# A change to a kernel

A Trainium2 kernel in raw Bass. Each change is traced through the code before it is run; then its result is given, and at the end why.

## The inputs

From the reference program:

~~~python
kernel_name = 'mk_macaron_d1_jaxref_r8_4b6b0a'
~~~

The reference program's inputs, by name, type and shape:

~~~text
L0_attn_x: float32 [1, 2048, 256]
L0_attn_w_project: float32 [768, 256]
L0_attn_w_out: float32 [256, 256]
L0_ffn_gate_W_packed: int32 [2048, 128]
L0_ffn_gate_scales: float32 [2048, 8]
L0_ffn_up_W_packed: int32 [2048, 128]
L0_ffn_up_scales: float32 [2048, 8]
L0_ffn_down_W_packed: int32 [256, 1024]
L0_ffn_down_scales: float32 [256, 64]
~~~

## The kernel

This version passes the check below. Parts that the changes do not touch are left out, as marked.

~~~python
import concourse.bass as bass
from concourse import mybir
from contextlib import ExitStack
def macaron_block(nc, x, w_project, w_out, gate_packed, gate_scales, up_packed, up_scales,
                  down_packed, down_scales, out):
    f32, f16, i32 = mybir.dt.float32, mybir.dt.float16, mybir.dt.int32
    ALU, ACT, AX = mybir.AluOpType, mybir.ActivationFunctionType, mybir.AxisListType
    P = 128
    T, D = x.shape[1], x.shape[2]
    F = gate_packed.shape[0]
    BLK = D // gate_scales.shape[1]
    HEADS, HD = 16, D // 16
    TT = T // P
    CT = 512
    NCH = T // CT
    TPC = CT // P
    NT = F // P
    KT = D // P
    NJ = NT // 2
    EPS = 1e-5
    GH = 4
    NG = HEADS // GH
    NPAIR = HEADS // 2
    BIG = 30000.0
    MSCALE = 256.0
    EXP_SCALE = float(HD) ** -0.5
    X_POW, W_POW, P_POW, V_POW = 11, 12, 14, 6
    I_POW = -8
    FP4_POW = 14
    ctx = ExitStack()
    with ctx:
        def sb(name, shape, dt):
            return ctx.enter_context(nc.sbuf_tensor(name, shape, dt))
        def sem(name):
            return ctx.enter_context(nc.semaphore(name))
        xres = sb("xres", [P, TT * D], f32)
        yn = sb("yn", [P, TPC, D], f32)
        xT = sb("xT", [P, 2, KT, CT], f16)
# ... lines 39 to 41 left out
        wp = sb("wp", [P, 2, KT, 3 * D], f16)
        wo = sb("wo", [P, KT, 2 * D], f16)
        v1 = sb("v1", [P, TT, HEADS, HD + 1], f32)
        ident = sb("ident", [P, P], f32)
# ... lines 46 to 59 left out
        s_qk = sb("s_qk", [P, 1], f32)
# ... lines 61 to 66 left out
        minus_half = sb("minus_half", [P, TPC], f32)
        half_sum = sb("half_sum", [P, 2, D], f32)
        m_part = sb("m_part", [P, 2, 2, 16], f32)
        m_neg = sb("m_neg", [P, 2, 16], f32)
        m_rows = sb("m_rows", [16, 2, 2, P], f16)
        att = sb("att", [P, 2, D], f32)
        attT = sb("attT", [P, 2, 2, KT, P], f16)
        recip = sb("recip", [P, 2, HEADS], f32)
        qreg = sb("qreg", [P, NPAIR, T], f16)
        kreg = sb("kreg", [P, NPAIR, T], f16)
        wreg = sb("wreg", [P, 8, CT], f32)
        qflat = qreg[:, :, :].rearrange("p a t -> p (a t)")
        inter = qflat.rearrange("p (s n t) -> p s n t", s=2, n=NT)
        kflat = kreg[:, :, :].rearrange("p a t -> p (a t)").bitcast(i32)
        gate_nat, up_nat, down_nat = (kflat[:, k * 2048:(k + 1) * 2048] for k in range(3))
# ... lines 82 to 87 left out
        prod_ring = wreg[:, 3:6, :]
        qk_flat = wreg[:, :, :].bitcast(f16).rearrange("p a b -> p (a b)")\
            .rearrange("p (r s m t) -> p r s m t", r=2, s=2, m=4)
        oT = qflat.bitcast(f32).rearrange("p (a t) -> p a t", a=NPAIR)
        ps = ctx.enter_context(nc.psum_tensor("ps", [P, 8 * 512], f32))
        def bank(b, n=512, at=0, width=1):
            return ps[:, 512 * b + at:512 * b + at + n]
        s_scales, s_packed = sem("scales_in"), [sem(f"packed_in{k}") for k in range(3)]
        s_proj_in, s_out_in = sem("proj_in"), sem("w_out_in")
        s_x = [sem(f"x_in{k}") for k in range(NCH)]
        s_const = sem("constants")
# ... lines 99 to 104 left out
        s_wt = sem("weights_transposed")
        s_wh, s_wl = sem("weights_high"), sem("weights_low")
        s_stats, s_yn = sem("stats_ready"), sem("normalised")
        s_xt, s_xh, s_xl = sem("x_transposed"), sem("xT_high"), sem("xT_low")
# ... lines 109 to 111 left out
        s_down_done, s_half, s_resid = sem("down_products"), sem("residual_half"), sem("residual_done")
        s_qk_ps, s_v_ps = sem("qk_products"), sem("v_products")
        s_qkh, s_qkl, s_v = sem("qk_high"), sem("qk_low"), sem("v_ready")
        s_stack, s_ones = [sem("stacks_in0"), sem("stacks_in1")], sem("key_ones")
        s_ascore, s_aread = sem("max_scores"), sem("max_scores_read")
        s_mneg = sem("maxima_ready")
        s_mdma = [sem("max_rows_in0"), sem("max_rows_in1")]
        s_score, s_p, s_pv, s_o = sem("scores"), sem("probs"), sem("pv_done"), sem("o_read")
# ... lines 120 to 124 left out
        NPIECE = 4
        groups = [("gate", j) for j in range(NJ)] + [("up", j) for j in range(NJ)] + \
                 [("down", j) for j in range(NJ)] + [("proj", j) for j in range(3)] + [("out", 0)]
        W_BANKS = 4
        LEAD = 3
        steps = [(NG * c + g, c, g, j) for c in range(NCH) for g in range(NG) for j in range(TPC * (c + 1))]
# ... lines 131 to 133 left out
        NGRP = NG * NCH
# ... lines 135 to 152 left out
        plan = {t: [] for t in range(-1, len(steps))}
# ... lines 154 to 160 left out
                plan[max(t, -1)].append(u)
            plan[max(end - 1, -1)].append(("negate", n, None))
            plan[max(end, -1)].append(("rows", n, None))
        in_slots = [(kind, n) for t in sorted(plan) for kind, n, _ in plan[t] if kind != "negate"]
        rows_written = {n: k + 1 for k, (kind, n) in enumerate(in_slots) if kind == "rows"}
        @block.sync
        def _(sp):
            sp.dma_start(sg[:, :, :].rearrange("p (j two) b -> p j (two b)", two=2),
                         gate_scales.rearrange("(j p two) b -> p j (two b)", p=P, two=2)).then_inc(s_scales, 16)
            sp.dma_start(su[:, :, :].rearrange("p (j two) b -> p j (two b)", two=2),
                         up_scales.rearrange("(j p two) b -> p j (two b)", p=P, two=2)).then_inc(s_scales, 16)
            sp.dma_start(sd[:, :, :], down_scales.rearrange("(k p) b -> p k b", p=P)).then_inc(s_scales, 16)
            sp.dma_start(proj_nat.rearrange("p (m d) -> p m d", d=D),
                         w_project.rearrange("(m p) d -> p m d", p=P)).then_inc(s_proj_in, 16)
            sp.dma_start(out_nat.rearrange("p (m d) -> p m d", d=D),
                         w_out.rearrange("(m p) d -> p m d", p=P)).then_inc(s_out_in, 16)
            for k, (dst, src) in enumerate(((gate_nat, gate_packed), (up_nat, up_packed))):
                sp.dma_start(dst.rearrange("p (j r) -> p j r", j=NJ),
                             src.rearrange("(j p two) c -> p j (two c)", p=P, two=2)).then_inc(s_packed[k], 16)
            sp.dma_start(down_nat.rearrange("p (k c) -> p k c", k=KT),
                         down_packed.rearrange("(k p) c -> p k c", p=P)).then_inc(s_packed[2], 16)
            sp.wait_ge(s_ones, 2)
            with sp.Fori(0, NCH // 2) as cc:
                for ring in range(2):
                    sp.wait_ge(s_qkl, cc * 8 + (4 * ring + 4))
                    for h in range(HEADS):
                        half, pair, row = h % 2, h // 2, HD * (h % 8)
                        for reg, tile0, parts in ((kreg, 2, (0, 0, 1)), (qreg, 0, (0, 1, 0))):
                            for k, part in enumerate(parts):
                                r = 64 * half + HD * k
                                sp.dma_start(reg[r:r + HD, pair, bass.ds(cc * (2 * CT) + ring * CT, CT)],
                                             qk_flat[row:row + HD, ring, part, tile0 + h // 8, :])\
                                  .then_inc(s_stack[ring], 16)
            for n in range(NGRP):
                c, g = n // NG, n % NG
                sp.wait_ge(s_aread, rows_written[n])
                for h in range(GH):
                    for part in range(2):
                        r = 64 * (h % 2) + 3 * HD + part
                        sp.dma_start(qreg[r:r + 1, 2 * g + h // 2, CT * c:CT * (c + 1)],
                                     m_rows[TPC * h:TPC * (h + 1), n % 2, part, :]).then_inc(s_mdma[n % 2], 16)
            for c in range(NCH):
                sp.wait_ge(s_resid, 1 + TPC * (NCH + c + 1))
                sp.dma_start(out[0, CT * c:CT * (c + 1), :].rearrange("(n p) d -> p n d", p=P),
                             xres[:, TPC * D * c:TPC * D * (c + 1)].rearrange("p (n d) -> p n d", d=D))\
                  .then_inc(s_store, 16)
            sp.wait_ge(s_store, 16 * NCH)
        def normalise(pool, own, job, chunk):
            pool.wait_ge(s_stats, job + 1)
            own(pool.tensor_scalar(neg_mean[:, :], mv[:, :, 0], -1.0, None, ALU.mult))
            own(pool.tensor_scalar(rstd[:, :], mv[:, :, 1], EPS, 2.0 ** (-2 * X_POW), ALU.add, ALU.mult))
            own(pool.tensor_tensor(rstd[:, :], rstd[:, :], minus_half[:, :], ALU.pow))
            if job:
                pool.wait_ge(s_xt, job)
            for n in range(TPC):
                last = pool.tensor_scalar(yn[:, n, :], xres[:, D * (TPC * chunk + n):D * (TPC * chunk + n + 1)],
                                          neg_mean[:, n:n + 1], rstd[:, n:n + 1], ALU.add, ALU.mult)
            last.then_inc(s_yn, 1)
        @block.gpsimd
        def _(pool):
            step = [0]
            def own(ins):
                ins.then_inc(s_pool, 1)
                step[0] += 1
                pool.wait_ge(s_pool, step[0])
            own(pool.memset(ident[:, :], 0.0))
            pool.affine_select(out=ident[:, :], in_=ident[:, :], compare_op=ALU.not_equal, fill=1.0,
                               base=0, pattern=[[-1, P]], channel_multiplier=1).then_inc(s_const, 1)
            own(pool.memset(minus_half[:, :], -0.5))
            pool.wait_ge(s_amax, 1)
            pool.partition_all_reduce(amax_all[:, :], amax[:, :], P, bass.bass_isa.ReduceOp.max)\
                .then_inc(s_amax_all, 1)
            normalise(pool, own, 0, 0)
            pool.wait_ge(s_scaled, 1)
            for m in range(3):
                for q in range(NPIECE):
                    n = NPIECE * m + q
                    pool.wait_ge(s_code, n + 1)
                    if n >= 4:
                        pool.wait_ge(s_wt, 2 * (n - 4) + 2)
                    rows = 4 if m < 2 else KT
                    codes = code_pair[n % 2].bitcast(f16).rearrange("p (r j two) -> p r j two", r=rows, two=2)
# ... lines 243 to 254 left out
            for a in range(2):
# ... lines 256 to 260 left out
                last = pool.affine_select(out=tri_b[half, :, :], in_=tri_b[half, :, :], compare_op=ALU.is_gt,
                                          fill=0.0, base=0, pattern=[[-64, 2], [1, P]], channel_multiplier=-1)
            last.then_inc(s_const, 1)
            pool.wait_ge(s_const, 2)
            for job in range(1, 3 * NCH):
                normalise(pool, own, job, job % NCH)
        def group_banks(k):
            kind, j = groups[k]
            src = bank(k % W_BANKS).rearrange("p (k n) -> p k n", k=KT)
            if kind in ("gate", "up", "proj"):
                w = {"gate": wg, "up": wu, "proj": wp}[kind]
                return src, [w[:, s, :, 256 * j:256 * j + 256] for s in range(2)]
            w, a = (wd, 2 * j) if kind == "down" else (wo, 0)
            return src, [w[:, a:a + 2, D * s:D * s + D] for s in range(2)]
        def down_bank(n):
            return bank(4 + n % 2)
        XT_BANKS = ps[:, 6 * 512:8 * 512].rearrange("p (k t) -> p k t", k=KT)
        def copy_o(act, n, t):
            c, g = n // NG, n % NG
            act.wait_ge(s_pv, t)
            act.activation(oT[:, 2 * g:2 * g + 2, CT // 2 * c:CT // 2 * (c + 1)],
                           bank(3).rearrange("p (a t) -> p a t", a=2), ACT.Copy).then_inc(s_o, 1)
        @block.scalar
        def _(act):
            for k in range(NCH):
                act.dma_start(xres[:, TPC * D * k:TPC * D * (k + 1)].rearrange("p (n d) -> p n d", d=D),
                              x[0, CT * k:CT * (k + 1), :].rearrange("(n p) d -> p n d", p=P)).then_inc(s_x[k], 16)
            act.sem_inc(s_gelu, 1)
            for k in range(len(groups)):
                src, (high, _) = group_banks(k)
                act.wait_ge(s_wt, k + 1)
                act.activation(high, src, ACT.Copy).then_inc(s_wh, 1)
            def x_high(job):
                act.wait_ge(s_xt, job + 1)
                act.activation(xT[:, 0, :, :], XT_BANKS, ACT.Copy).then_inc(s_xh, 1)
            def ffn_chunk(cc, job):
                for n in range(NT):
                    act.wait_ge(s_gate, cc * NT + (n + 1))
                    act.wait_ge(s_prod, cc * NT + (1 if n < 3 else n - 1))
                    act.activation(gelu_ring[:, n % 3, :], bank(n % 2), ACT.Gelu_apprx_tanh,
                                   scale=gelu_in[:, 0:1]).then_inc(s_gelu, 1)
                if job is not None:
                    x_high(job)
# ... lines 304 to 306 left out
            ffn_chunk(NCH - 1, NCH)
            for c in range(NCH):
                if c >= 2:
                    act.wait_ge(s_stack[c % 2], 16 * 6 * HEADS)
                for m in range(4):
                    act.wait_ge(s_qk_ps, 4 * c + m + 1)
                    act.activation(qk_flat[:, c % 2, 0, m, :], bank(m), ACT.Copy,
                                   scale=s_qk[:, 0:1]).then_inc(s_qkh, 1)
                for n in range(TPC):
                    act.wait_ge(s_v_ps, TPC * c + n + 1)
                    act.activation(v1[:, TPC * c + n, :, 0:HD],
                                   bank(4 + n % 2, D).rearrange("p (h e) -> p h e", e=HD), ACT.Copy,
                                   scale=2.0 ** (V_POW - X_POW - P_POW)).then_inc(s_v, 1)
                if c < NCH - 1:
                    x_high(NCH + c + 1)
            for ring in range(2):
                act.wait_ge(s_stack[ring], 16 * 6 * HEADS * NCH // 2)
            for t, (n, c, g, j) in enumerate(steps):
                if n and t == first_step[n]:
                    read_o = (n - 1, t)
# ... lines 327 to 329 left out
                for h in range(GH):
                    b = GH * t + h
                    act.wait_ge(s_score, b + 1)
                    if b >= 8:
                        act.wait_ge(s_pv, (b - 8) // GH + 1)
                    act.activation(wreg[:, b % 8, 0:CT - q0], bank(b % 3, CT - q0), ACT.Exp,
                                   scale=EXP_SCALE).then_inc(s_p, 1)
# ... lines 337 to 339 left out
            for i in range(TT):
                act.wait_ge(s_attT, i + 1)
                if i >= 2:
                    act.wait_ge(s_oproj, i - 1)
# ... lines 344 to 350 left out
        def _(dve):
            step = [0]
            def own(ins):
                ins.then_inc(s_dve, 1)
                step[0] += 1
                dve.wait_ge(s_dve, step[0])
# ... lines 357 to 368 left out
            def statistics(chunk, n):
                dve.bn_stats(stats[:, n, :], xres[:, bass.ds(chunk * (TPC * D) + n * D, D)]).then_inc(s_dve, 1)
            def aggregate():
                for n in range(TPC):
                    last = dve.bn_aggr(mv[:, n, :], stats[:, n, :])
                last.then_inc(s_stats, 1)
# ... lines 375 to 398 left out
            def weights_low(k):
                src, (high, low) = group_banks(k)
                dve.wait_ge(s_wh, k + 1)
                dve.tensor_tensor(low, src, high, ALU.subtract).then_inc(s_wl, 1)
# ... lines 403 to 411 left out
                def like(t):
                    return t if m < 2 else t.rearrange("p (k c) -> p k c", k=KT)
# ... lines 414 to 429 left out
            def x_low(job):
                dve.wait_ge(s_xh, job + 1)
                dve.tensor_tensor(xT[:, 1, :, :], XT_BANKS, xT[:, 0, :, :], ALU.subtract).then_inc(s_xl, 1)
            FFN_STEPS = TPC
            def ffn_chunk(cc, c, job, chunk, base):
                def low(n):
                    dve.wait_ge(s_ihigh, cc * NT + (n + 1))
                    dve.tensor_tensor(inter[:, 1, n, :], prod_ring[:, n % 3, :], inter[:, 0, n, :],
                                      ALU.subtract).then_inc(s_inter, 1)
                dve.wait_ge(s_down_done, cc * TPC + 1)
                for n in range(NT):
                    if n >= 3:
                        dve.wait_ge(s_inter, cc * NT + (n - 2))
                    dve.wait_ge(s_up, cc * NT + (n + 1))
                    dve.wait_ge(s_gelu, cc * NT + (n + 2))
                    dve.scalar_tensor_tensor(out=prod_ring[:, n % 3, :], in0=bank(2 + n % 2),
                                             scalar=kappa[:, 0:1], in1=gelu_ring[:, n % 3, :],
                                             op0=ALU.mult, op1=ALU.mult).then_inc(s_prod, 1)
                    if job is not None and n == 4 + TPC:
                        dve.wait_ge(s_dve, base + TPC)
                    if n:
                        low(n - 1)
                    dve.wait_ge(s_prod, cc * NT + (n + 2))
                    dve.tensor_copy(inter[:, 0, n, :], prod_ring[:, n % 3, :]).then_inc(s_ihigh, 1)
                    if job is not None and 4 <= n < 4 + TPC:
                        if n == 4:
                            dve.wait_ge(s_yn, job)
                        statistics(chunk, n - 4)
                    if job is not None and n == 4 + TPC:
                        aggregate()
                low(NT - 1)
                if job is not None:
                    x_low(job)
                for n in range(TPC):
                    dve.wait_ge(s_down_done, cc * TPC + (n + 2))
                    dst = xres[:, bass.ds(c * (TPC * D) + n * D, D)]
                    dve.scalar_tensor_tensor(out=half_sum[:, n % 2, :], in0=down_bank(n)[:, D:2 * D],
                                             scalar=s_down[:, 0:1], in1=dst, op0=ALU.mult,
                                             op1=ALU.add).then_inc(s_half, 1)
                    dve.wait_ge(s_half, cc * TPC + (n + 1))
                    dve.scalar_tensor_tensor(out=dst, in0=down_bank(n)[:, 0:D], scalar=s_down[:, 0:1],
                                             in1=half_sum[:, n % 2, :], op0=ALU.mult,
                                             op1=ALU.add).then_inc(s_resid, 1)
            x_low(0)
            for k in range(1, NCH):
# ... lines 475 to 477 left out
            step[0] += FFN_STEPS * (NCH - 1)
            ffn_chunk(NCH - 1, NCH - 1, NCH, 0, step[0])
            step[0] += FFN_STEPS
            for half in range(2):
                dve.memset(kreg[64 * half + 32:64 * half + 64, :, :], MSCALE).then_inc(s_ones, 1)
            for c in range(NCH):
                for m in range(4):
                    dve.wait_ge(s_qkh, 4 * c + m + 1)
                    dve.scalar_tensor_tensor(out=qk_flat[:, c % 2, 1, m, :], in0=bank(m), scalar=s_qk[:, 0:1],
                                             in1=qk_flat[:, c % 2, 0, m, :], op0=ALU.mult,
                                             op1=ALU.subtract).then_inc(s_qkl, 1)
                if c < NCH - 1:
                    dve.wait_ge(s_yn, NCH + c + 1)
                    for n in range(TPC):
                        statistics(c + 1, n)
                    step[0] += TPC
                    dve.wait_ge(s_dve, step[0])
                    aggregate()
                    x_low(NCH + c + 1)
            dve.wait_ge(s_qkl, 4 * NCH)
            dve.memset(bank(3), 0.0).then_inc(s_o, 1)
            slot = 0
            for t in range(-1, len(steps)):
                for kind, n, unit in plan[t]:
                    c, r = n // NG, n % 2
                    if kind == "negate":
                        dve.wait_ge(s_aread, read)
                        if c < 2:
                            dve.tensor_scalar(m_neg[:, r, :], m_part[:, r, 0, :], -1.0 / MSCALE, None,
                                              ALU.mult).then_inc(s_mneg, 1)
                        else:
                            own(dve.tensor_tensor(m_part[:, r, 0, :], m_part[:, r, 0, :], m_part[:, r, 1, :],
                                                  ALU.max))
                            dve.tensor_scalar(m_neg[:, r, :], m_part[:, r, 0, :], -1.0 / MSCALE, None,
                                              ALU.mult).then_inc(s_mneg, 1)
                        continue
                    at = 4 + 2 * (slot % 2)
                    dve.wait_ge(s_ascore, slot + 1)
                    if kind == "rows":
                        if n >= 2:
                            dve.wait_ge(s_mdma[r], 16 * 2 * GH * (n // 2))
                        own(dve.tensor_copy(m_rows[:, r, 0, :], ps[0:16, 512 * at:512 * at + P]))
                        dve.tensor_tensor(m_rows[:, r, 1, :], ps[0:16, 512 * at:512 * at + P],
                                          m_rows[:, r, 0, :], ALU.subtract).then_inc(s_aread, 1)
                    else:
                        segs, width, (part, q, h, cnt) = unit
                        if cnt == 2:
                            src = ps[:, 512 * at:512 * at + 1024].rearrange("p (a n) -> p a n", a=2)[:, :, 0:width]
                        else:
                            src = ps[:, 512 * at:512 * at + width].rearrange("p (a n) -> p a n", a=1)
                        dst = m_part[:, r, part, TPC * h + q:TPC * (h + cnt - 1) + q + 1:TPC]
                        dve.tensor_reduce(dst, src, AX.X, ALU.max).then_inc(s_aread, 1)
                        read = slot + 1
                    slot += 1
            def o_normalised(i):
                dve.wait_ge(s_onat, i + 1)
                o = bank(i % 2).rearrange("p (h e) -> p h e", e=32)
                own(dve.reciprocal(recip[:, i % 2, :], o[:, :, HD]))
                a = att[:, i % 2, :].rearrange("p (h e) -> p h e", e=HD)
                dve.tensor_tensor(a, o[:, :, 0:HD],
                                  recip[:, i % 2, :].unsqueeze(2).to_broadcast([P, HEADS, HD]), ALU.mult)\
                   .then_inc(s_att, 1)
            def o_low(i):
                dve.wait_ge(s_atth, i + 1)
                dve.tensor_tensor(attT[:, i % 2, 1, :, :], bank(2 + i % 2, D).rearrange("p (k t) -> p k t", k=KT),
                                  attT[:, i % 2, 0, :, :], ALU.subtract).then_inc(s_attl, 1)
            def o_added(i):
                dve.wait_ge(s_oproj, i + 1)
# ... lines 546 to 571 left out
        def _(pe):
# ... lines 573 to 599 left out
            def transpose_x(job):
                pe.wait_ge(s_yn, job + 1)
                for n in range(TPC):
                    v = yn[:, n, :].rearrange("p (j k) -> p j k", k=KT)
                    for kt in range(KT):
                        last = pe.transpose(XT_BANKS[:, kt, P * n:P * n + P], v[:, :, kt], ident[:, :])
                last.then_inc(s_xt, 1)
            def three_passes(dst, w, cols):
                for kt in range(KT):
                    pe.matmul(dst, w[:, 0, kt, cols], xT[:, 0, kt, :], start=(kt == 0), stop=False)
                    pe.matmul(dst, w[:, 0, kt, cols], xT[:, 1, kt, :], start=False, stop=False)
                    last = pe.matmul(dst, w[:, 1, kt, cols], xT[:, 0, kt, :], start=False, stop=(kt == KT - 1))
                return last
            def ffn_chunk(cc, job_here, job):
                pe.wait_ge(s_xl, job_here + 1)
                for n in range(NT):
                    cols = slice(P * n, P * n + P)
                    pe.wait_ge(s_gelu, cc * NT + (1 if n < 2 else n))
                    three_passes(bank(n % 2), wg, cols).then_inc(s_gate, 1)
                    pe.wait_ge(s_prod, cc * NT + (1 if n < 2 else n))
                    three_passes(bank(2 + n % 2), wu, cols).then_inc(s_up, 1)
                if job is not None:
                    transpose_x(job)
                for m in range(TPC):
                    pe.wait_ge(s_resid, cc * TPC + (1 if m < 2 else m))
                    tok = slice(P * m, P * m + P)
                    for n in range(NT):
                        if m == 0:
                            pe.wait_ge(s_inter, cc * NT + (n + 1))
                        pe.matmul(down_bank(m), inter[:, 0, n, tok], wd[:, n, :], start=(n == 0), stop=False)
                        last = pe.matmul(down_bank(m)[:, 0:D], inter[:, 1, n, tok], wd[:, n, 0:D],
                                         start=False, stop=(n == NT - 1))
                    last.then_inc(s_down_done, 1)
            transpose_x(0)
            with pe.Fori(0, NCH - 1) as c:
                ffn_chunk(c, c, c + 1)
            ffn_chunk(NCH - 1, NCH - 1, NCH)
            for c in range(NCH):
                pe.wait_ge(s_xl, NCH + c + 1)
                for m in range(4):
                    if c:
                        pe.wait_ge(s_qkl, 4 * (c - 1) + m + 1)
                    three_passes(bank(m), wp, slice(P * m, P * m + P)).then_inc(s_qk_ps, 1)
                for n in range(TPC):
                    if TPC * c + n >= 2:
                        pe.wait_ge(s_v, TPC * c + n - 1)
                    else:
                        pe.wait_ge(s_resid, 1 + TPC * NCH)
                    dst, tok = bank(4 + n % 2, D), slice(P * n, P * n + P)
                    for kt in range(KT):
                        cols = slice(2 * D, 3 * D)
                        pe.matmul(dst, xT[:, 0, kt, tok], wp[:, 0, kt, cols], start=(kt == 0), stop=False)
                        pe.matmul(dst, xT[:, 0, kt, tok], wp[:, 1, kt, cols], start=False, stop=False)
                        last = pe.matmul(dst, xT[:, 1, kt, tok], wp[:, 0, kt, cols], start=False,
                                         stop=(kt == KT - 1))
                    last.then_inc(s_v_ps, 1)
                if c < NCH - 1:
                    transpose_x(NCH + c + 1)
            slot = [0]
            def maximum_unit(kind, n, unit):
                if kind == "negate":
                    return
                c, g = n // NG, n % NG
                at = 4 + 2 * (slot[0] % 2)
                if slot[0] >= 2:
                    pe.wait_ge(s_aread, slot[0] - 1)
                if kind == "rows":
                    pe.wait_ge(s_mneg, n + 1)
                    last = pe.transpose(ps[0:16, 512 * at:512 * at + P], m_neg[:, n % 2, :], ident[:, :])
                else:
                    for k, (h, i, k0, k1) in enumerate(unit[0]):
                        half, pair = 64 * (h % 2), 2 * g + h // 2
                        for m in range(k0, k1, 512):
                            w = min(512, k1 - m)
                            dst = bank(at + k + (m - k0) // 512, w)
                            diag = P * i - m
                            last = pe.matmul(dst, qreg[half:half + 3 * HD, pair, P * i:P * i + P],
                                             kreg[half:half + 3 * HD, pair, m:m + w],
                                             start=True, stop=not 0 <= diag < w)
                            if 0 <= diag < w:
                                last = masked(dst[:, diag:diag + P], tri_a, half)
                last.then_inc(s_ascore, 1)
                slot[0] += 1
            def masked(dst, tri, half):
                for r in range(2):
                    last = pe.matmul(dst[:, 64 * r:64 * r + 64], tri[half:half + 64, r, :],
                                     big_id[half:half + 64, :], start=False, stop=(r == 1))
                return last
            def scores(t, h):
                n, c, g, j = steps[t]
                b = GH * t + h
                if b >= 3:
                    pe.wait_ge(s_p, b - 2)
                half, pair = 64 * (h % 2), 2 * g + h // 2
                q0 = max(0, P * (j - TPC * c))
                dst = bank(b % 3, CT - q0)
                diag = j >= TPC * c
                rows = slice(half, half + 3 * HD + 2)
                last = pe.matmul(dst, kreg[rows, pair, P * j:P * j + P], qreg[rows, pair, CT * c + q0:CT * (c + 1)],
                                 start=True, stop=not diag)
                if diag:
                    last = masked(dst[:, 0:P], tri_b, half)
                last.then_inc(s_score, 1)
            def weighted_values(t):
                n, c, g, j = steps[t]
                q0 = max(0, P * (j - TPC * c))
                if j == 0:
                    pe.wait_ge(s_o, n + 1)
                for h in range(GH):
                    b = GH * t + h
                    pe.wait_ge(s_p, b + 1)
                    last = pe.matmul(bank(3, CT - q0, q0)[32 * h:32 * h + HD + 1, :], v1[:, j, GH * g + h, :],
                                     wreg[:, b % 8, 0:CT - q0], start=(j == 0), stop=(j == TPC * (c + 1) - 1))
                last.then_inc(s_pv, 1)
            pe.wait_ge(s_const, 2)
            for ring in range(2):
                pe.wait_ge(s_stack[ring], 16 * 6 * HEADS * NCH // 2)
            pe.wait_ge(s_v, TT)
            pe.wait_ge(s_xl, 2 * NCH)
            pe.wait_ge(s_qkl, 4 * NCH)
            for u in plan[-1]:
                maximum_unit(*u)
            for t in range(len(steps)):
                if t == first_step[steps[t][0]]:
                    n = steps[t][0]
                    pe.wait_ge(s_mdma[n % 2], 16 * 2 * GH * (n // 2 + 1))
                units = plan[t]
                scores(t, 0)
                scores(t, 1)
# ... lines 729 to 737 left out
            for i in range(TT + 2):
                if i < TT:
                    c, q = i // TPC, i % TPC
                    if i == 0:
                        pe.wait_ge(s_p, GH * len(steps))
                        pe.wait_ge(s_o, 1 + NGRP)
                    if i >= 2:
                        pe.wait_ge(s_att, i - 1)
                    for g in range(NG):
                        last = pe.transpose(bank(i % 2, P, P * g),
                                            oT[:, 2 * g + q // 2, CT // 2 * c + P * (q % 2):CT // 2 * c + P * (q % 2) + P],
                                            ident[:, :])
                    last.then_inc(s_onat, 1)
                if 1 <= i <= TT:
                    k = i - 1
# ... lines 753 to 773 left out
_INS = ["L0_attn_x", "L0_attn_w_project", "L0_attn_w_out", "L0_ffn_gate_W_packed", "L0_ffn_gate_scales",
        "L0_ffn_up_W_packed", "L0_ffn_up_scales", "L0_ffn_down_W_packed", "L0_ffn_down_scales"]
def kernel(**inputs):
# ... lines 777 to 782 left out
    for name in _INS:
        a = _np.ascontiguousarray(inputs[name])
        arrays[f"in_{name}"] = a
        args.append(nc.dram_tensor(f"in_{name}", a.shape, _mybir.dt.from_np(a.dtype), kind="ExternalInput").ap())
    shape = inputs["L0_attn_x"].shape
    args.append(nc.dram_tensor("out_x", shape, _mybir.dt.float32, kind="ExternalOutput").ap())
# ... lines 789 to 792 left out
~~~

## The check

Each version is built for the chip and then run in the instruction-level simulator with its race detector on. The run must end, and the outputs must be finite and agree with the reference within bounds. A version can fail by a data race, a semaphore race, a deadlock, NaN or inf, wrong values, a read of memory that it has not written, or a refusal by the build. The simulator fills memory that was never written with NaN and refuses most reads of bytes that still belong to an earlier tile.

## Change 1, to the kernel above

~~~diff
--- before.py
+++ after.py
@@ -23,6 +23,7 @@
     NPAIR = HEADS // 2
     BIG = 30000.0
     MSCALE = 256.0
+    MSCALE_PAIR = 0x5C005C00
     EXP_SCALE = float(HD) ** -0.5
     X_POW, W_POW, P_POW, V_POW = 11, 12, 14, 6
     I_POW = -8
@@ -67,15 +68,16 @@
         minus_half = sb("minus_half", [P, TPC], f32)
         half_sum = sb("half_sum", [P, 2, D], f32)
         m_part = sb("m_part", [P, 2, 2, 16], f32)
-        m_neg = sb("m_neg", [P, 2, 16], f32)
-        m_rows = sb("m_rows", [16, 2, 2, P], f16)
+        m_split = sb("m_split", [P, 2, 2, 2, 8], f16)
+        m_rows = sb("m_rows", [32, 2, P], f16)
+        ident16 = sb("ident16", [P, P], f16)
         att = sb("att", [P, 2, D], f32)
         attT = sb("attT", [P, 2, 2, KT, P], f16)
         recip = sb("recip", [P, 2, HEADS], f32)
-        qreg = sb("qreg", [P, NPAIR, T], f16)
+        qreg = sb("qreg", [P, NCH, NPAIR, CT], f16)
         kreg = sb("kreg", [P, NPAIR, T], f16)
         wreg = sb("wreg", [P, 8, CT], f32)
-        qflat = qreg[:, :, :].rearrange("p a t -> p (a t)")
+        qflat = qreg[:, :, :, :].rearrange("p c a t -> p (c a t)")
         inter = qflat.rearrange("p (s n t) -> p s n t", s=2, n=NT)
         kflat = kreg[:, :, :].rearrange("p a t -> p (a t)").bitcast(i32)
         gate_nat, up_nat, down_nat = (kflat[:, k * 2048:(k + 1) * 2048] for k in range(3))
@@ -88,7 +90,8 @@
         prod_ring = wreg[:, 3:6, :]
         qk_flat = wreg[:, :, :].bitcast(f16).rearrange("p a b -> p (a b)")\
             .rearrange("p (r s m t) -> p r s m t", r=2, s=2, m=4)
-        oT = qflat.bitcast(f32).rearrange("p (a t) -> p a t", a=NPAIR)
+        oT = qflat.bitcast(f32).rearrange("p (c g t) -> p c g t", c=NCH, g=NG)
+        qk_dram = nc.dram_tensor("qk_split", [2, 4, P, T], f16, kind="Internal").ap()
         ps = ctx.enter_context(nc.psum_tensor("ps", [P, 8 * 512], f32))
         def bank(b, n=512, at=0, width=1):
             return ps[:, 512 * b + at:512 * b + at + n]
@@ -112,7 +115,8 @@
         s_down_done, s_half, s_resid = sem("down_products"), sem("residual_half"), sem("residual_done")
         s_qk_ps, s_v_ps = sem("qk_products"), sem("v_products")
         s_qkh, s_qkl, s_v = sem("qk_high"), sem("qk_low"), sem("v_ready")
-        s_stack, s_ones = [sem("stacks_in0"), sem("stacks_in1")], sem("key_ones")
+        s_qk_out, s_ones = sem("qk_in_dram"), sem("key_ones")
+        s_stack = [sem(f"stacks_in{k}") for k in range(NCH)]
         s_ascore, s_aread = sem("max_scores"), sem("max_scores_read")
         s_mneg = sem("maxima_ready")
         s_mdma = [sem("max_rows_in0"), sem("max_rows_in1")]
@@ -161,6 +165,12 @@
                 plan[max(t, -1)].append(u)
             plan[max(end - 1, -1)].append(("negate", n, None))
             plan[max(end, -1)].append(("rows", n, None))
+        k = plan[-1].index(("rows", 0, None))
+        plan[-1][k:k + 4] = plan[-1][k + 1:k + 4] + [plan[-1][k]]
+        QKV_GROUPS = 4 + TPC
+        def early_units(k):
+            n = len(plan[-1])
+            return plan[-1][n * k // QKV_GROUPS:n * (k + 1) // QKV_GROUPS]
         in_slots = [(kind, n) for t in sorted(plan) for kind, n, _ in plan[t] if kind != "negate"]
         rows_written = {n: k + 1 for k, (kind, n) in enumerate(in_slots) if kind == "rows"}
         @block.sync
@@ -179,26 +189,29 @@
                              src.rearrange("(j p two) c -> p j (two c)", p=P, two=2)).then_inc(s_packed[k], 16)
             sp.dma_start(down_nat.rearrange("p (k c) -> p k c", k=KT),
                          down_packed.rearrange("(k p) c -> p k c", p=P)).then_inc(s_packed[2], 16)
-            sp.wait_ge(s_ones, 2)
-            with sp.Fori(0, NCH // 2) as cc:
-                for ring in range(2):
-                    sp.wait_ge(s_qkl, cc * 8 + (4 * ring + 4))
-                    for h in range(HEADS):
-                        half, pair, row = h % 2, h // 2, HD * (h % 8)
-                        for reg, tile0, parts in ((kreg, 2, (0, 0, 1)), (qreg, 0, (0, 1, 0))):
-                            for k, part in enumerate(parts):
-                                r = 64 * half + HD * k
-                                sp.dma_start(reg[r:r + HD, pair, bass.ds(cc * (2 * CT) + ring * CT, CT)],
-                                             qk_flat[row:row + HD, ring, part, tile0 + h // 8, :])\
-                                  .then_inc(s_stack[ring], 16)
+            sp.wait_ge(s_ones, 1)
+            for c in range(NCH):
+                cols = slice(CT * c, CT * (c + 1))
+                sp.wait_ge(s_qkl, 4 * c + 4)
+                sp.dma_start(qk_dram[:, :, :, cols].rearrange("s m p t -> p s m t"),
+                             qk_flat[:, c % 2, :, :, :]).then_inc(s_qk_out, 16)
+                sp.wait_ge(s_qk_out, 16 * (c + 1))
+                for reg, m0, parts in ((kreg, 2, (0, 0, 1)), (qreg, 0, (0, 1, 0))):
+                    for half in range(2):
+                        for k, part in enumerate(parts):
+                            r = 64 * half + HD * k
+                            src = qk_dram[part, m0:m0 + 2, :, cols]\
+                                .rearrange("m (p a d) t -> a d (m p) t", a=2, d=HD)[half]
+                            dst = kreg[r:r + HD, :, cols] if reg is kreg else qreg[r:r + HD, c, :, :]
+                            sp.dma_start(dst, src).then_inc(s_stack[c], 16)
             for n in range(NGRP):
                 c, g = n // NG, n % NG
                 sp.wait_ge(s_aread, rows_written[n])
-                for h in range(GH):
-                    for part in range(2):
-                        r = 64 * (h % 2) + 3 * HD + part
-                        sp.dma_start(qreg[r:r + 1, 2 * g + h // 2, CT * c:CT * (c + 1)],
-                                     m_rows[TPC * h:TPC * (h + 1), n % 2, part, :]).then_inc(s_mdma[n % 2], 16)
+                for a in range(2):
+                    r = 64 * a + 3 * HD
+                    dst = qreg[r:r + 2, c, 2 * g:2 * g + 2, :].rearrange("r a t -> r (a t)")
+                    sp.dma_start(dst.rearrange("r (k q) -> r k q", q=P),
+                                 m_rows[16 * a:16 * a + 16, n % 2, :]).then_inc(s_mdma[n % 2], 16)
             for c in range(NCH):
                 sp.wait_ge(s_resid, 1 + TPC * (NCH + c + 1))
                 sp.dma_start(out[0, CT * c:CT * (c + 1), :].rearrange("(n p) d -> p n d", p=P),
@@ -227,6 +240,9 @@
             pool.affine_select(out=ident[:, :], in_=ident[:, :], compare_op=ALU.not_equal, fill=1.0,
                                base=0, pattern=[[-1, P]], channel_multiplier=1).then_inc(s_const, 1)
             own(pool.memset(minus_half[:, :], -0.5))
+            own(pool.memset(ident16[:, :], 0.0))
+            own(pool.affine_select(out=ident16[:, :], in_=ident16[:, :], compare_op=ALU.not_equal, fill=1.0,
+                                   base=0, pattern=[[-1, P]], channel_multiplier=1))
             pool.wait_ge(s_amax, 1)
             pool.partition_all_reduce(amax_all[:, :], amax[:, :], P, bass.bass_isa.ReduceOp.max)\
                 .then_inc(s_amax_all, 1)
@@ -262,6 +278,9 @@
                                           fill=0.0, base=0, pattern=[[-64, 2], [1, P]], channel_multiplier=-1)
             last.then_inc(s_const, 1)
             pool.wait_ge(s_const, 2)
+            pool.wait_ge(s_wt, len(groups))
+            pool.memset(kflat, MSCALE_PAIR).then_inc(s_ones, 1)
+            pool.wait_ge(s_ones, 1)
             for job in range(1, 3 * NCH):
                 normalise(pool, own, job, job % NCH)
         def group_banks(k):
@@ -278,8 +297,7 @@
         def copy_o(act, n, t):
             c, g = n // NG, n % NG
             act.wait_ge(s_pv, t)
-            act.activation(oT[:, 2 * g:2 * g + 2, CT // 2 * c:CT // 2 * (c + 1)],
-                           bank(3).rearrange("p (a t) -> p a t", a=2), ACT.Copy).then_inc(s_o, 1)
+            act.activation(oT[:, c, g, :], bank(3), ACT.Copy).then_inc(s_o, 1)
         @block.scalar
         def _(act):
             for k in range(NCH):
@@ -307,20 +325,19 @@
             ffn_chunk(NCH - 1, NCH)
             for c in range(NCH):
                 if c >= 2:
-                    act.wait_ge(s_stack[c % 2], 16 * 6 * HEADS)
+                    act.wait_ge(s_qk_out, 16 * (c - 1))
                 for m in range(4):
                     act.wait_ge(s_qk_ps, 4 * c + m + 1)
-                    act.activation(qk_flat[:, c % 2, 0, m, :], bank(m), ACT.Copy,
+                    act.activation(qk_flat[:, c % 2, 0, m, :], bank(m % 2), ACT.Copy,
                                    scale=s_qk[:, 0:1]).then_inc(s_qkh, 1)
                 for n in range(TPC):
                     act.wait_ge(s_v_ps, TPC * c + n + 1)
                     act.activation(v1[:, TPC * c + n, :, 0:HD],
-                                   bank(4 + n % 2, D).rearrange("p (h e) -> p h e", e=HD), ACT.Copy,
+                                   bank(2 + n % 2, D).rearrange("p (h e) -> p h e", e=HD), ACT.Copy,
                                    scale=2.0 ** (V_POW - X_POW - P_POW)).then_inc(s_v, 1)
                 if c < NCH - 1:
                     x_high(NCH + c + 1)
-            for ring in range(2):
-                act.wait_ge(s_stack[ring], 16 * 6 * HEADS * NCH // 2)
+            act.wait_ge(s_qk_out, 16 * NCH)
             for t, (n, c, g, j) in enumerate(steps):
                 if n and t == first_step[n]:
                     read_o = (n - 1, t)
@@ -478,14 +495,47 @@
             step[0] += FFN_STEPS * (NCH - 1)
             ffn_chunk(NCH - 1, NCH - 1, NCH, 0, step[0])
             step[0] += FFN_STEPS
-            for half in range(2):
-                dve.memset(kreg[64 * half + 32:64 * half + 64, :, :], MSCALE).then_inc(s_ones, 1)
+            slot, read = [0], [0]
+            def maxima(kind, n, unit):
+                c, r = n // NG, n % 2
+                at = 4 + 2 * (slot[0] % 2)
+                if kind == "negate":
+                    dve.wait_ge(s_aread, read[0])
+                    m = m_part[:, r, 0, :]
+                    if c >= 2:
+                        own(dve.tensor_tensor(m, m, m_part[:, r, 1, :], ALU.max))
+                    m = m.rearrange("p (a k) -> p a k", a=2)
+                    own(dve.tensor_scalar(m_split[:, r, :, 0, :], m, -1.0 / MSCALE, None, ALU.mult))
+                    dve.scalar_tensor_tensor(out=m_split[:, r, :, 1, :], in0=m, scalar=-1.0 / MSCALE,
+                                             in1=m_split[:, r, :, 0, :], op0=ALU.mult,
+                                             op1=ALU.subtract).then_inc(s_mneg, 1)
+                    return
+                dve.wait_ge(s_ascore, slot[0] + 1)
+                if kind == "rows":
+                    if n >= 2:
+                        dve.wait_ge(s_mdma[r], 16 * 2 * (n // 2))
+                    dve.tensor_copy(m_rows[:, r, :], ps[0:32, 512 * at:512 * at + P // 2].bitcast(f16))\
+                       .then_inc(s_aread, 1)
+                else:
+                    segs, width, (part, q, h, cnt) = unit
+                    if cnt == 2:
+                        src = ps[:, 512 * at:512 * at + 1024].rearrange("p (a n) -> p a n", a=2)[:, :, 0:width]
+                    else:
+                        src = ps[:, 512 * at:512 * at + width].rearrange("p (a n) -> p a n", a=1)
+                    col = 8 * (h % 2) + TPC * (h // 2) + q
+                    dve.tensor_reduce(m_part[:, r, part, col:col + 8 * (cnt - 1) + 1:8], src, AX.X, ALU.max)\
+                       .then_inc(s_aread, 1)
+                    read[0] = slot[0] + 1
+                slot[0] += 1
             for c in range(NCH):
                 for m in range(4):
                     dve.wait_ge(s_qkh, 4 * c + m + 1)
-                    dve.scalar_tensor_tensor(out=qk_flat[:, c % 2, 1, m, :], in0=bank(m), scalar=s_qk[:, 0:1],
+                    dve.scalar_tensor_tensor(out=qk_flat[:, c % 2, 1, m, :], in0=bank(m % 2), scalar=s_qk[:, 0:1],
                                              in1=qk_flat[:, c % 2, 0, m, :], op0=ALU.mult,
                                              op1=ALU.subtract).then_inc(s_qkl, 1)
+                    if c == NCH - 1:
+                        for u in early_units(m):
+                            maxima(*u)
                 if c < NCH - 1:
                     dve.wait_ge(s_yn, NCH + c + 1)
                     for n in range(TPC):
@@ -494,41 +544,14 @@
                     dve.wait_ge(s_dve, step[0])
                     aggregate()
                     x_low(NCH + c + 1)
-            dve.wait_ge(s_qkl, 4 * NCH)
+            for k in range(4, QKV_GROUPS):
+                for u in early_units(k):
+                    maxima(*u)
+            dve.wait_ge(s_v, TT)
             dve.memset(bank(3), 0.0).then_inc(s_o, 1)
-            slot = 0
-            for t in range(-1, len(steps)):
-                for kind, n, unit in plan[t]:
-                    c, r = n // NG, n % 2
-                    if kind == "negate":
-                        dve.wait_ge(s_aread, read)
-                        if c < 2:
-                            dve.tensor_scalar(m_neg[:, r, :], m_part[:, r, 0, :], -1.0 / MSCALE, None,
-                                              ALU.mult).then_inc(s_mneg, 1)
-                        else:
-                            own(dve.tensor_tensor(m_part[:, r, 0, :], m_part[:, r, 0, :], m_part[:, r, 1, :],
-                                                  ALU.max))
-                            dve.tensor_scalar(m_neg[:, r, :], m_part[:, r, 0, :], -1.0 / MSCALE, None,
-                                              ALU.mult).then_inc(s_mneg, 1)
-                        continue
-                    at = 4 + 2 * (slot % 2)
-                    dve.wait_ge(s_ascore, slot + 1)
-                    if kind == "rows":
-                        if n >= 2:
-                            dve.wait_ge(s_mdma[r], 16 * 2 * GH * (n // 2))
-                        own(dve.tensor_copy(m_rows[:, r, 0, :], ps[0:16, 512 * at:512 * at + P]))
-                        dve.tensor_tensor(m_rows[:, r, 1, :], ps[0:16, 512 * at:512 * at + P],
-                                          m_rows[:, r, 0, :], ALU.subtract).then_inc(s_aread, 1)
-                    else:
-                        segs, width, (part, q, h, cnt) = unit
-                        if cnt == 2:
-                            src = ps[:, 512 * at:512 * at + 1024].rearrange("p (a n) -> p a n", a=2)[:, :, 0:width]
-                        else:
-                            src = ps[:, 512 * at:512 * at + width].rearrange("p (a n) -> p a n", a=1)
-                        dst = m_part[:, r, part, TPC * h + q:TPC * (h + cnt - 1) + q + 1:TPC]
-                        dve.tensor_reduce(dst, src, AX.X, ALU.max).then_inc(s_aread, 1)
-                        read = slot + 1
-                    slot += 1
+            for t in range(len(steps)):
+                for u in plan[t]:
+                    maxima(*u)
             def o_normalised(i):
                 dve.wait_ge(s_onat, i + 1)
                 o = bank(i % 2).rearrange("p (h e) -> p h e", e=32)
@@ -634,27 +657,6 @@
             with pe.Fori(0, NCH - 1) as c:
                 ffn_chunk(c, c, c + 1)
             ffn_chunk(NCH - 1, NCH - 1, NCH)
-            for c in range(NCH):
-                pe.wait_ge(s_xl, NCH + c + 1)
-                for m in range(4):
-                    if c:
-                        pe.wait_ge(s_qkl, 4 * (c - 1) + m + 1)
-                    three_passes(bank(m), wp, slice(P * m, P * m + P)).then_inc(s_qk_ps, 1)
-                for n in range(TPC):
-                    if TPC * c + n >= 2:
-                        pe.wait_ge(s_v, TPC * c + n - 1)
-                    else:
-                        pe.wait_ge(s_resid, 1 + TPC * NCH)
-                    dst, tok = bank(4 + n % 2, D), slice(P * n, P * n + P)
-                    for kt in range(KT):
-                        cols = slice(2 * D, 3 * D)
-                        pe.matmul(dst, xT[:, 0, kt, tok], wp[:, 0, kt, cols], start=(kt == 0), stop=False)
-                        pe.matmul(dst, xT[:, 0, kt, tok], wp[:, 1, kt, cols], start=False, stop=False)
-                        last = pe.matmul(dst, xT[:, 1, kt, tok], wp[:, 0, kt, cols], start=False,
-                                         stop=(kt == KT - 1))
-                    last.then_inc(s_v_ps, 1)
-                if c < NCH - 1:
-                    transpose_x(NCH + c + 1)
             slot = [0]
             def maximum_unit(kind, n, unit):
                 if kind == "negate":
@@ -665,15 +667,18 @@
                     pe.wait_ge(s_aread, slot[0] - 1)
                 if kind == "rows":
                     pe.wait_ge(s_mneg, n + 1)
-                    last = pe.transpose(ps[0:16, 512 * at:512 * at + P], m_neg[:, n % 2, :], ident[:, :])
+                    last = pe.transpose(ps[0:32, 512 * at:512 * at + P // 2].bitcast(f16),
+                                        m_split[:, n % 2, :, :, :].rearrange("p a s k -> p (a s k)"), ident16[:, :])
                 else:
+                    if g == 0 and c and unit[2][1:3] == (0, 0) and unit[2][0] == 0:
+                        pe.wait_ge(s_stack[c], 16 * 12)
                     for k, (h, i, k0, k1) in enumerate(unit[0]):
                         half, pair = 64 * (h % 2), 2 * g + h // 2
                         for m in range(k0, k1, 512):
                             w = min(512, k1 - m)
                             dst = bank(at + k + (m - k0) // 512, w)
                             diag = P * i - m
-                            last = pe.matmul(dst, qreg[half:half + 3 * HD, pair, P * i:P * i + P],
+                            last = pe.matmul(dst, qreg[half:half + 3 * HD, c, pair, P * (i - TPC * c):P * (i - TPC * c) + P],
                                              kreg[half:half + 3 * HD, pair, m:m + w],
                                              start=True, stop=not 0 <= diag < w)
                             if 0 <= diag < w:
@@ -695,7 +700,7 @@
                 dst = bank(b % 3, CT - q0)
                 diag = j >= TPC * c
                 rows = slice(half, half + 3 * HD + 2)
-                last = pe.matmul(dst, kreg[rows, pair, P * j:P * j + P], qreg[rows, pair, CT * c + q0:CT * (c + 1)],
+                last = pe.matmul(dst, kreg[rows, pair, P * j:P * j + P], qreg[rows, c, pair, q0:CT],
                                  start=True, stop=not diag)
                 if diag:
                     last = masked(dst[:, 0:P], tri_b, half)
@@ -711,18 +716,41 @@
                     last = pe.matmul(bank(3, CT - q0, q0)[32 * h:32 * h + HD + 1, :], v1[:, j, GH * g + h, :],
                                      wreg[:, b % 8, 0:CT - q0], start=(j == 0), stop=(j == TPC * (c + 1) - 1))
                 last.then_inc(s_pv, 1)
-            pe.wait_ge(s_const, 2)
-            for ring in range(2):
-                pe.wait_ge(s_stack[ring], 16 * 6 * HEADS * NCH // 2)
-            pe.wait_ge(s_v, TT)
-            pe.wait_ge(s_xl, 2 * NCH)
+            for c in range(NCH):
+                pe.wait_ge(s_xl, NCH + c + 1)
+                if c == NCH - 1:
+                    pe.wait_ge(s_const, 2)
+                    pe.wait_ge(s_resid, 1 + TPC * NCH)
+                for m in range(4):
+                    if 4 * c + m >= 2:
+                        pe.wait_ge(s_qkl, 4 * c + m - 1)
+                    three_passes(bank(m % 2), wp, slice(P * m, P * m + P)).then_inc(s_qk_ps, 1)
+                    if c == NCH - 1:
+                        if m == 0:
+                            pe.wait_ge(s_stack[0], 16 * 12)
+                        for u in early_units(m):
+                            maximum_unit(*u)
+                for n in range(TPC):
+                    if TPC * c + n >= 2:
+                        pe.wait_ge(s_v, TPC * c + n - 1)
+                    dst, tok = bank(2 + n % 2, D), slice(P * n, P * n + P)
+                    for kt in range(KT):
+                        cols = slice(2 * D, 3 * D)
+                        pe.matmul(dst, xT[:, 0, kt, tok], wp[:, 0, kt, cols], start=(kt == 0), stop=False)
+                        pe.matmul(dst, xT[:, 0, kt, tok], wp[:, 1, kt, cols], start=False, stop=False)
+                        last = pe.matmul(dst, xT[:, 1, kt, tok], wp[:, 0, kt, cols], start=False,
+                                         stop=(kt == KT - 1))
+                    last.then_inc(s_v_ps, 1)
+                    if c == NCH - 1:
+                        for u in early_units(4 + n):
+                            maximum_unit(*u)
+                if c < NCH - 1:
+                    transpose_x(NCH + c + 1)
             pe.wait_ge(s_qkl, 4 * NCH)
-            for u in plan[-1]:
-                maximum_unit(*u)
             for t in range(len(steps)):
                 if t == first_step[steps[t][0]]:
                     n = steps[t][0]
-                    pe.wait_ge(s_mdma[n % 2], 16 * 2 * GH * (n // 2 + 1))
+                    pe.wait_ge(s_mdma[n % 2], 16 * 2 * (n // 2 + 1))
                 units = plan[t]
                 scores(t, 0)
                 scores(t, 1)
@@ -745,8 +773,7 @@
                         pe.wait_ge(s_att, i - 1)
                     for g in range(NG):
                         last = pe.transpose(bank(i % 2, P, P * g),
-                                            oT[:, 2 * g + q // 2, CT // 2 * c + P * (q % 2):CT // 2 * c + P * (q % 2) + P],
-                                            ident[:, :])
+                                            oT[:, c, g, P * q:P * q + P], ident[:, :])
                     last.then_inc(s_onat, 1)
                 if 1 <= i <= TT:
                     k = i - 1
~~~

### Trace

1. The diff, hunk by hunk.
 - Constants: adds `MSCALE_PAIR`.
 - Buffers: `m_neg` becomes `m_split` (f16), `m_rows` becomes [32,2,P], `ident16` is new, and `qreg` is laid out as [P,NCH,NPAIR,CT]. `oT` is re-viewed and DRAM `qk_dram` is new.
 - Semaphores: adds `s_qk_out`; `s_stack` becomes one per chunk.
 - Plan: "rows 0" moves three entries later, and `early_units` is new.
 - sync: the stacks go through DRAM, with 12 DMAs per chunk and 2 row DMAs per group.
 - gpsimd: fills `ident16` and memsets `kflat`.
 - scalar: `copy_o` uses the new view, QK reads banks 0-1, V reads banks 2-3, and the `s_stack` waits become `s_qk_out` waits.
 - vector: `maxima` becomes a function interleaved with the last chunk; `s_v` is waited before the bank 3 memset.
 - tensor: the QKV loop moves, with early maxima interleaved. `wait_ge(s_v, TT)`, `wait_ge(s_xl, 2*NCH)` and the up-front stack waits go.

2. Sizes. The views of `kflat`, `inter` and `oT` fit T=2048, D=256, NCH=4, TPC=4, HD=16, NT=16, NG=4. SBUF shrinks by 256 bytes per partition: `m_rows` -512, `ident16` +256, `m_split` equal to `m_neg`.

3. Is the key filler right? 0x5C00 is f16 256.0. The 32-bit word has set bits between 30 and 10, a span of 21, so it is exact even through fp32. The fill covers rows 48, 49, 112 and 113 as well as the stack rows. `pool.wait_ge(s_wt, len(groups))` puts it after the last weight transpose, and `sp.wait_ge(s_ones, 1)` puts it before the stack DMAs.

4. Stack addressing. Head h sits in tile h//8 at row 16*(h%8). The view `"m (p a d) t -> a d (m p) t"` has p=4, a=2, d=16. The m step (128*T) equals four p steps (32*T), so (m p) is the pair h//2 and a is h%2. Both sides are [16,8,512]. Each chunk has 2 registers x 2 halves x 3 parts = 12 DMAs, which `16 * 12` matches. The DRAM read follows `wait_ge(s_qk_out, 16*(c+1))`, the completion wait the Trainium skill (DMA: Bandwidth & Descriptors) requires before a dependent DMA.

5. Is `qk_flat` reused safely? At c=2 ACT waits `s_qk_out` 16, the store of chunk 0; at c=3 it waits 32. Before Exp it waits 64. DVE's low halves follow ACT's high halves through `s_qkh`. These uses are ordered.

6. Row layout. `m_split` column is 16a+8s+4*(h//2)+q, and the transpose gives 32 rows. DMA a moves rows 16a..16a+15 into [2,8,128] at partitions 64a+48 and 64a+49: s selects the partition, then pair, then q. The values match. The sources of the old row DMAs also differed in shape from their destinations ([1,512] from [4,128]), so equal element counts were enough there. Two DMAs per group give 32, as in `16 * 2 * (n // 2 + 1)`.

7. Is the f16 transpose legal? Input, identity and output are all f16. The Trainium skill (PSUM) says transposes write the input dtype, and pairs land correctly at unit step and an aligned start; here 128 elements start at a word boundary. The DVE copy reads f16, which is allowed. `ident16` is finished under `own` before the second `s_const` increment, which PE waits for.

8. `oT[:, c, g, :]` covers f32 offsets c*2048+g*512, exactly `qreg[:, c, 2g:2g+2, :]`. Its readers, the scores and maxima of that group, precede the `s_pv` wait. The final transpose at P*q reads the same tokens.

9. The `s_resid` wait moved to the last chunk. Banks 4-5 are next used by early maxima, after `wait_ge(s_resid, 17)`, so the banks are covered. Could chunk 3's last residual be unordered with `statistics(3, n)` at c=2? The chain runs from later DVE `s_qkl` increments to PE (which waits 4c+m-1), ACT, and back by `s_qkh`. DVE is strict FIFO, and the code relies on in-order completion in `last.then_inc(s_stats, 1)`. The chain closes it.

10. Banks 0-1 in QK. Job k=4c+m waits `s_qkl` k-1, so job k-2 has been read. In the last chunk k=15 waits 14, and later `wait_ge(s_qkl, 16)` precedes the scores. Banks 0 and 1 are free for scores b=0 and b=1.

11. Banks 6-7 in early maxima. The last `wait_ge(s_xl, NCH+c+1)` is 8 = 2*NCH, so the removed `s_xl` wait is subsumed.

12. Banks 2-3 in V. For c=3: n=0 bank 2, n=1 bank 3, n=2 bank 2, n=3 bank 3. ACT reads n=2 and raises `s_v` to 15, then n=3 to 16. PE's own last wait, at n=3, is `s_v` >= 12+3-1 = 14. The next writer of bank 3 is DVE's memset after `wait_ge(s_v, TT)`, and PE then waits `s_o`. Bank 3 is ordered.

13. Who next writes bank 2? `scores(0, 2)` has b=2 and `bank(b % 3)` is bank 2. Its guard is `if b >= 3`, so it has no wait. The old program had `pe.wait_ge(s_v, TT)` ahead of it, and did not use bank 2 for V either. Does another wait replace it? `s_qkl` 16 needs only `s_qkh` 16, which ACT raises before the V copies. `s_mdma[0]` 32 comes from SP, which waits `s_aread` for rows 0; DVE does that in the early units, before its `s_v` wait. `s_stack[0]` also has no ACT V copy behind it. `weighted_values(0)` waits `s_o`, but needs `s_p` 3 and thus `scores(0, 2)` first.

14. One indirect route remains: a maxima unit of `plan[0]` placed before `scores(0, 2)`. With s0 slots in `plan[-1]`, the first such unit waits `s_aread` s0-1, the second s0, the third s0+1. Only the third needs a DVE read behind `wait_ge(s_v, TT)`. Three units would have to precede score 2 of step 0. The plan generator and the lines after `scores(t, 1)` are left out. Group 1 has about eight reduces, and the moved "rows 0" suggests three or more already sit in `plan[-1]`, so three before score 2 looks unlikely.

15. The other user of V data, `v1`, is safe: `s_p` comes from Exp, later on ACT's in-order stream. `s_p` and `s_aread` are each met by one ordered source. Early rows 0 needs no `s_mdma`, so no cycle appears.

16. Weighing. Addresses, dtypes and counts hold. The weak access is PE's write of bank 2 in `scores(0, 2)` against ACT's read of V tile 14 in the same bank, with nothing printed ordering them. Timing may separate them, but the race detector asks for an order. The forecast is a PSUM data race, with doubt only about the unseen placement of maxima units.

Verdict before the run: it fails with a data race (chance of passing: 35 in 100).

### Result

The version failed with a data race.

~~~text
PsumBankConflict: PSUM bank conflict (core 0): PE WRITE(ps) and the earlier Activation READ(ps) both use PSUM bank 2, partitions 0-31, and nothing orders them: the earlier instruction is Activation instruction #135 and engine PE is only synchronized with Activation instructions through #134.
Prior Instruction I-679 : ACT Activation wait:S[v_products]>=15 out=[dt.float32@v1_set+3808:[[4352, 128], [17, 16], [1, 16]]] in=[dt.float32@ps_set+1024:[[4096, 128], [1, 256]], 0, 0.0000019073486328125, 0] func=ActivationFunctionType.Copy  update:S[v_ready]++1
Current Instruction I-6231 :  PE Matmult out=[dt.float32@ps_set+1024:[[4096, 128], [1, 512]]] in=[dt.float16@qreg_set+512:[[16384, 50], [1, 512]], dt.float16@kreg_set+2048:[[16384, 50], [1, 128]]] start_tensor_calc=True stop_tensor_calc=False tile_size=(64, 128) tile_position=(0, 0) 
~~~

## Trying a fix

Step 13 found it: Activation #135, waiting `v_products` 15, is the copy of V tile 14 from bank 2; the PE matmul is `scores(0, 2)`. PE's last `s_v` wait, 14, covers only #134. The dropped `pe.wait_ge(s_v, TT)` must return before the scores.

~~~diff
--- before.py
+++ after.py
@@ -748,4 +748,5 @@
                     transpose_x(NCH + c + 1)
             pe.wait_ge(s_qkl, 4 * NCH)
+            pe.wait_ge(s_v, TT)
             for t in range(len(steps)):
                 if t == first_step[steps[t][0]]:
~~~

`s_v` reaches 16 only after ACT has read V tiles 14 and 15, so every score write to bank 2 is ordered behind them. PE has issued all V products and early maxima by then, and ACT's copies need only `s_v_ps`, so no wait cycle arises. Counts and space stay unchanged. The remaining risk is a later fault that this early stop hid, for instance in the row DMAs or the f16 transpose. Chance of passing: 85 in 100.

The patched version passed the check.

The run confirms that ordering PE's scores behind ACT's reads of V suffices for the check; the patched version was not run on a chip. The patch cures the fault and keeps the rest of the change. "must return before the scores" is too strong: `scores(0, 0)` and `scores(0, 1)` write banks 0 and 1, so a wait for 15 before `scores(0, 2)` would order bank 2. What is given up includes overlap of those two scores with the last V copies, and of `scores(0, 2)` with the copy of tile 15.

## Why change 1 failed

The rule comes from the Trainium skill (PSUM): two engines that touch one bank and quadrant need an order between them. Before the change, V stayed in banks 4-5 and `pe.wait_ge(s_v, TT)` stood ahead of the score loop, so these lines were protected twice.

On a chip, not run, an overlap would raise `PSUM_COLLISION` and mostly return wrong data to the reader, by the same page. A PE write landing before the read would also corrupt V. Timing decides whether either happens.

The trace in hindsight. The trace's forecast was right. Steps 12 and 13 decided it, and they hold. Step 14 rested on left-out plan lines and a guess ("looks unlikely"). The message settles that doubt: no maxima unit gave PE the missing order before `scores(0, 2)`. The patched version also settles, for the simulator only, the questions of steps 3 to 11 on the key filler, DRAM stacks, row layout, f16 transpose and moved `s_resid` wait, since it keeps them all.

To carry over. When a PSUM user moves to other banks or a semaphore wait on it is removed, find the next access to each of its banks from another engine, read or write, and check its first trips, where a ring guard such as `if b >= 3` gives no wait, against the semaphore value that the last user raises.
